# A change to a kernel

A Trainium2 kernel in raw Bass. Each change is traced through the code before it is run; then its result is given, and at the end why.

## The inputs

The reference program's inputs, by name, type and shape:

~~~text
L0_attn_hidden_states: float32 [2, 512, 256]
L0_attn_Wq: float32 [256, 2048]
L0_attn_Wk: float32 [256, 2048]
L0_attn_Wv: float32 [256, 2048]
L0_attn_Wo: float32 [2048, 256]
L0_attn_bo: float32 [256]
L0_ffn_router_w: float32 [256, 8]
L0_ffn_gate_w: float32 [8, 256, 256]
L0_ffn_up_w: float32 [8, 256, 256]
L0_ffn_down_w: float32 [8, 256, 256]
L0_ffn_shared_gate_w: float32 [256, 256]
L0_ffn_shared_up_w: float32 [256, 256]
L0_ffn_shared_down_w: float32 [256, 256]
L1_attn_Wqkv: float32 [256, 384]
L1_attn_bqkv: float32 [384]
L1_attn_Wo: float32 [256, 256]
L1_attn_bo: float32 [256]
L1_ffn_router_w: float32 [256, 8]
L1_ffn_gate_w: float32 [8, 256, 256]
L1_ffn_up_w: float32 [8, 256, 256]
L1_ffn_down_w: float32 [8, 256, 256]
L1_ffn_shared_gate_w: float32 [256, 256]
L1_ffn_shared_up_w: float32 [256, 256]
L1_ffn_shared_down_w: float32 [256, 256]
~~~

## The kernel

This version passes the check below. Parts that the changes do not touch are left out, as marked.

~~~python
from contextlib import ExitStack
import concourse.bass as bass
from concourse import mybir
F32 = mybir.dt.float32
F32R = mybir.dt.float32r
BF16 = mybir.dt.bfloat16
I32 = mybir.dt.int32
U32 = mybir.dt.uint32
ALU = mybir.AluOpType
ACT = mybir.ActivationFunctionType
AX = mybir.AxisListType
P = 128
B, S, D = 2, 512, 256
NT = B * S // P
TB = S // P
KC = D // P
# ... lines 17 to 36 left out
NQ, NKV, HD = 32, 8, 8
GH = NQ // NKV
QKV = HD * (NQ + 2 * NKV)
KEND = HD * (NQ + NKV)
HW = 32
NKT = B * NKV // GH
# ... lines 43 to 45 left out
NG = B * NKV
SCALE = float(1.0 / HD ** 0.5)
def build(nc, a, out):
    ctx = ExitStack()
    with ctx:
        def sem(name):
            return ctx.enter_context(nc.semaphore(name))
        def at(name, shape, dt, where):
# ... lines 54 to 59 left out
            assert where[0] <= LIMIT, (name, where[0], LIMIT, here[0])
# ... lines 61 to 65 left out
        x = at("x", [P, NT, D], F32, here)
        in_xn = [here[0]]
        xn_id = at("xn_id", [P, NT, D + 2], F32, here)
        xn = xn_id[:, :, 0:D]
        in_xT = [here[0]]
        xT = at("xT", [P, KC, B * S], F32, here)
        in_y, l1_in_y = [here[0]], [here[0]]
        y = at("y", [P, NT, D], F32, here)
        ident = at("ident", [P, P], F32, here)
# ... lines 75 to 98 left out
        bo0 = at("bo0", [P, D], F32, here)
        bo1 = at("bo1", [P, D], F32, here)
        zeros = at("zeros", [P, D], F32, here)
        router = [at(f"router{l}", [P, KC, 32], F32, here) for l in range(2)]
        shared_gu = at("shared_gu", [P, KC, 2 * F], F32, here)
        shared_d = at("shared_d", [P, FC, D], F32, here)
# ... lines 105 to 107 left out
        xn_hi = at("xn_hi", [P, NT, D], F32R, l0)
        xn_lo = at("xn_lo", [P, NT, D], F32R, l0)
        wk_f, wq_f, wv_f = (at(n, [P, KC, SL], F32, l0) for n in ("wk_f", "wq_f", "wv_f"))
        wo_f = at("wo_f", [P, CH, D], F32, l0)
# ... lines 112 to 119 left out
        kvo_hi = [at(f"kvo_hi{b}", [P, CH, D], F32R, l0) for b in range(B)]
        kvo_lo = [at(f"kvo_lo{b}", [P, CH, D], F32R, l0) for b in range(B)]
# ... lines 122 to 131 left out
        w_d = at("w_d", [P, E, FC, D], F32, me)
        l1 = [me[0]]
        y_shared = at("y_shared", [P, NT, D], F32, me)
        xg = [at(f"xg{i}", [P, D + 2], F32, me) for i in range(NXG)]
# ... lines 136 to 139 left out
        yr = [at(f"yr{i}", [P, D], F32, me) for i in range(4)]
# ... lines 141 to 159 left out
        pr = [at(f"pr{i}", [P, GH, S], F32, l1) for i in range(3)]
# ... lines 161 to 165 left out
        ks = [at(f"ks{b}", [P, TB, NKV, HW], F32, l1) for b in range(B)]
        vals = at("vals", [P, NT, NKV, VW], F32, l1)
# ... lines 168 to 170 left out
        wo1 = at("wo1", [P, KC, D], F32, l1)
        mx = [at(f"mx{i}", [P, TB, GH], F32, l1) for i in range(2)]
        mr = [at(f"mr{i}", [P, TB, GH], F32, l1) for i in range(2)]
        mp = at("mp", [P, MAXN, TB * GH], BF16, l1)
        dn = at("dn", [P, TB, GH], F32, l1)
        taken = [at(f"taken{i}", [P, TB, GH, HD + 1], F32, l1) for i in range(2)]
        over, minus = (at(n, [P, TB, GH, 1], F32, l1) for n in ("over", "minus"))
        qT1 = [at(f"qT1_{i}", [P, S], F32R, l1_in_y) for i in range(2)]
        qT2 = [at(f"qT2_{i}", [P, S], F32R, l1_in_y) for i in range(2)]
        psum = ctx.enter_context(nc.psum_tensor("psum", [P, 8 * 512], F32))
        ps = [psum[:, i * 512:(i + 1) * 512] for i in range(8)]
        sorted_x = [nc.dram_tensor(f"sorted_x{l}", [SORTED, D + 2], F32).ap() for l in range(2)]
        routed_y = [nc.dram_tensor(f"routed_y{l}", [SORTED + B * S, D], F32).ap() for l in range(2)]
# ... lines 184 to 206 left out
        y_ready = sem("y_ready")
# ... lines 208 to 230 left out
        s1_made, max_read, max_ready = sem("s1_made"), sem("max_read"), sem("max_ready")
        s2_made, exp_ready = sem("s2_made"), sem("exp_ready")
        av_done, oT_ready, att_ready = sem("av_done"), sem("oT_ready"), sem("att_ready")
        att_taken, att_chain = sem("att_taken"), sem("att_chain")
        attT_made, proj_made = sem("attT_made"), sem("proj_made")
        att0_copied, att1_copied = sem("att0_copied"), sem("att1_copied")
# ... lines 237 to 256 left out
        PRODUCTS = [x_ for x_ in STREAM if x_[1][0] != "OUT"]
        BY_ACT = [x_ for x_ in PRODUCTS if x_[1][0] in ("K", "G", "Q", "KVO")]
        BY_DVE = [x_ for x_ in PRODUCTS if x_[1][0] in ("K", "S", "KV", "N", "KVO", "BC")]
# ... lines 260 to 266 left out
        def bank(s, n):
            return ps[PRODUCTS.index((s, n)) % BANKS]
        acc = [[ps[4 + 2 * b + i] for i in range(2)] for b in range(B)]
# ... lines 270 to 323 left out
        def pad_rows(sp, l):
            n = SORTED // P
            rows = sorted_x[l].rearrange("(r p) d -> p r d", p=P)
            load(sp, rows[:, :, 0:D], zeros[:].unsqueeze(1).to_broadcast([P, n, D]), zeroed)
            sp.dma_start(rows[:, :, D:D + 2], pad_no[:].bitcast(F32), allow_slow_non_contiguous=True).then_inc(zeroed, 16)
# ... lines 329 to 344 left out
        def sp_moe(sp, l):
# ... lines 346 to 355 left out
            if l == 0:
                load(sp, wqkv_in[:], a["L1_attn_Wqkv"].rearrange("(c p) n -> p c n", p=P), l1_loaded)
                load(sp, bqkv_in[:], a["L1_attn_bqkv"].partition_broadcast(P), l1_loaded)
                load(sp, wo1[:], a["L1_attn_Wo"].rearrange("(c p) n -> p c n", p=P), l1_loaded)
# ... lines 360 to 371 left out
        def gpsimd_program(pool):
# ... lines 373 to 388 left out
            link(g.memset(ident[:], 0.0))
            g.affine_select(out=ident[:], in_=ident[:], compare_op=ALU.not_equal, fill=1.0, base=0,
# ... lines 391 to 436 left out
        def order_heads(pool):
# ... lines 438 to 440 left out
            for to, src in rows:
                for s_ in range(2):
                    cols = slice(s_ * NQ // 2 * HD, (s_ + 1) * NQ // 2 * HD)
                    g.tensor_copy(to[:, cols].rearrange("p (h r d) -> p r h d", r=GH, d=HD),
                                  src[:, cols].rearrange("p (r h d) -> p r h d", r=GH, d=HD)).then_inc(l1_ordered, 1)
                g.tensor_copy(to[:, NQ * HD:], src[:, NQ * HD:]).then_inc(l1_ordered, 1)
        L1_ORDERED = 3 * (KC + 1)
        def pool_l0(pool, link, weight_lo):
            g = nc.gpsimd
            for half in range(2):
                sl = slice(half * TB, (half + 1) * TB)
                pool.wait_ge(split_hi, half + 1)
                g.tensor_tensor(xn_lo[:, sl], xn[:, sl], xn_hi[:, sl].bitcast(F32), ALU.subtract).then_inc(split_lo, 1)
# ... lines 454 to 483 left out
        def pool_moe(pool, l):
            g = nc.gpsimd
            g.iota(xn_id[:, :, D:D + 1].bitcast(U32), pattern=[[P, NT], [0, 1]], base=SORTED,
# ... lines 487 to 489 left out
            for half in range(2):
# ... lines 491 to 493 left out
                g.tensor_scalar(xn_id[:, sl, D + 1:D + 2], half_score[:, sl].unsqueeze(2), 0.5, 0.5, ALU.mult,
# ... lines 495 to 500 left out
            for r in range(NR):
                pool.wait_ge(yr_ready[l], NSF + r + 1)
                g.indirect_dma_start(routed_y[l][:, :], bass.IndirectOffsetOnAxis(
                    ap=xg[r % NXG][:, D:D + 1].bitcast(U32), axis=0), yr[r % 4][:], None).then_inc(yr_stored[l][r % 4], 16)
# ... lines 505 to 507 left out
        def vector_program(dve):
# ... lines 509 to 514 left out
            def mark(ins):
                count[0] += 1
                ins.then_inc(dve_chain, 1)
            def settle():
                dve.wait_ge(dve_chain, count[0])
            dve.wait_ge(consts, 4)
            by_row = ident[:].rearrange("p (t q r) -> p r t q", t=TB, r=NORMS)
            v.tensor_reduce(pick_q[:], by_row[:, :, :, 0:2], AX.X, ALU.add).then_inc(const_casts, 1)
            v.tensor_reduce(lo_rows4[:], ident[:].rearrange("p (t r) -> p t r", t=TB)[:, :, NORMS:2 * NORMS], AX.X,
# ... lines 524 to 532 left out
            def tile_stats(src, t):
                mark(v.bn_stats(stat[:, t, :], src[:, t, :]))
            def close_stats(of, half):
                settle()
                sl = slice(half * TB, (half + 1) * TB)
                for t in range(half * TB, (half + 1) * TB):
                    mark(v.bn_aggr(mv[:, t, :], stat[:, t, :]))
                settle()
                v.tensor_scalar(var[of][:, sl], mv[:, sl, 1], EPS, None, ALU.add).then_inc(var_ready[of], 1)
                v.tensor_scalar(nmean[of][:, sl], mv[:, sl, 0], -1.0, None, ALU.mult).then_inc(var_ready[of], 1)
            def y_tiles(p, tiles, make_y):
                for t in tiles:
                    make_y(t)
                for t in tiles:
                    dve.wait_ge(y_ready, p * NT + t + 1)
                    tile_stats(y, t)
            sums_from = [0, 0]
            def sum_x(p, half):
                sums_from[half] = count[0]
                dve.wait_ge(rstd_ready[1], 2 * (2 * p + half) + 1)
                if p:
                    dve.wait_ge(x_summed, (p - 1) * NT + (half + 1) * TB)
                for t in range(half * TB, (half + 1) * TB):
                    ins = v.scalar_tensor_tensor(x[:, t, :], y[:, t, :], rstd[1][:, t:t + 1], x[:, t, :],
                                                 ALU.mult, ALU.add)
                    if p == BLOCKS - 1:
# ... lines 559 to 572 stand in the diff
                    v.tensor_scalar(xn[:, t, :], x[:, t, :], mv[:, t, 0:1], rstd[0][:, t:t + 1], ALU.subtract,
                                    ALU.mult).then_inc(xn_ready[half], 1)
            def round_x(half):
                sl = slice(half * TB, (half + 1) * TB)
                dve.wait_ge(xn_ready[half], TB)
                v.tensor_copy(xn_hi[:, sl], xn[:, sl]).then_inc(split_hi, 1)
            def turn_lo(i):
                dve.wait_ge(xT_ready, i + 1)
                cols = slice(i * 256, (i + 1) * 256)
                v.tensor_tensor(xT_lo[:, :, cols], ps[4 + i][:].rearrange("p (c n) -> p c n", c=KC),
                                xT_hi[:, :, cols].bitcast(F32), ALU.subtract).then_inc(xT_lo_ready, 1)
            for half in range(2):
                for t in range(half * TB, (half + 1) * TB):
                    dve.wait_ge(x_loaded[t // 2], 16)
                    tile_stats(x, t)
                close_stats(0, half)
# ... lines 589 to 594 left out
            def l0_y(t):
                dve.wait_ge(out_done, t // 2 + 1)
                v.tensor_tensor(y[:, t, :], acc[t // TB][t % TB // 2][:, t % 2 * D:(t % 2 + 1) * D], bo0[:],
                                ALU.add).then_inc(y_ready, 1)
            def first_batch(i):
                if i == 1:
                    dve.wait_ge(small_loaded, SMALL)
                    y_tiles(0, (0, 1), l0_y)
                elif i == 2:
                    y_tiles(0, (2, 3), l0_y)
                    close_stats(1, 0)
                elif i == 3:
                    close_x(0, 0)
            dve_l0(dve, link, mark, settle, first_batch)
            for pair in ((4, 5), (6, 7)):
                y_tiles(0, pair, l0_y)
            close_stats(1, 1)
            close_x(0, 1)
            moe_y = dve_moe(dve, link, 0, normalise_x)
            y_tiles(1, range(0, 2), moe_y)
            y_tiles(1, range(2, 4), moe_y)
            close_stats(1, 0)
            y_tiles(1, range(4, 6), moe_y)
            close_x(1, 0)
# ... lines 619 to 626 stand in the diff
            close_x(2, 1)
            moe_y = dve_moe(dve, link, 1, normalise_x)
            for half in range(2):
                for t in range(half * TB, (half + 1) * TB, 2):
                    y_tiles(3, (t, t + 1), moe_y)
                close_stats(1, half)
            for half in range(2):
                sum_x(3, half)
        def dve_l0(dve, link, mark, settle, first_batch):
            v = nc.vector
            def q_low(s, b, j):
                dve.wait_ge(q_hi_ready, (s * B + b) * CH + j + 1)
                v.tensor_tensor(q_lo[b][:, j], q[b][:, j], q_hi[b][:, j].bitcast(F32), ALU.subtract).then_inc(q_lo_ready, 1)
            for s, n in BY_DVE:
# ... lines 641 to 652 left out
                if kind == "K":
                    if s:
                        dve.wait_ge(ksum_ready, (s - 1) * B + b + 1)
                    ins = v.scalar_tensor_tensor(k_lo[b][:, i], pt[:], 0.0, k_hi[b][:, i].bitcast(F32),
                                                 ALU.max, ALU.subtract)
                elif kind == "S":
                    sums = pt[:].rearrange("p (j m) -> p j m", j=CH)[:, :, 0:2]
                    for part in range(2):
                        ins = v.tensor_tensor(nk[b][:].rearrange("p (j m) -> p j m", j=CH)[:, :, part * NORMS:part * NORMS + 2], sums,
                                              same_head[:, 0:P:HC].unsqueeze(1).to_broadcast([P, CH, 2]), ALU.mult)
                        if part == 0:
                            mark(ins)
                elif kind == "KV":
                    for h in range(2):
# ... lines 667 to 669 left out
                        if h == 0:
                            mark(ins)
# ... lines 672 to 682 left out
                elif kind == "KVO":
                    ins = v.tensor_tensor(kvo_lo[b][:, 2 * i:2 * i + 2], pt[:].rearrange("p (j m) -> p j m", j=2),
                                          kvo_hi[b][:, 2 * i:2 * i + 2].bitcast(F32), ALU.subtract)
                else:
                    ins = v.tensor_tensor(q[b][:, i], q[b][:, i], pt[:], ALU.mult)
# ... lines 688 to 695 left out
        def dve_moe(dve, link, l, normalise_x):
            v = nc.vector
            def gated(u):
# ... lines 699 to 702 left out
                up = ps[2 + u % 2][:, F:2 * F]
                if r is None:
                    ins = v.tensor_tensor(h[u % 2][:], sg[u % 2][:], up, ALU.mult)
                else:
                    ins = v.scalar_tensor_tensor(h[u % 2][:], up, xg[r % NXG][:, D + 1:D + 2], sg[u % 2][:], ALU.mult, ALU.mult)
                ins.then_inc(h_ready[l], 1)
            def take_down(u):
# ... lines 710 to 714 left out
                v.tensor_copy(dst, ps[6 + u % 2][:, 0:D]).then_inc(yr_ready[l], 1)
            def complete(t):
                v.tensor_scalar(x[:, t, :], x[:, t, :], shift[1][:, t:t + 1], None, ALU.add).then_inc(x_summed, 1)
            def copy_logits(half):
                dve.wait_ge(logits_made[l], 2 * half + 1)
                v.tensor_copy(lgT[half][0:HC, :], ps[LOGIT_BANK[half]][0:HC, 0:2 * P]).then_inc(lgT_ready[l], 1)
            def choose(half):
                sl = slice(half * TB, (half + 1) * TB)
                lg = ps[LOGIT_BANK[half]][:, 2 * P:3 * P].rearrange("p (i j m) -> p j i m", i=2, j=2)[:, :, :, 0:E]
# ... lines 724 to 733 left out
            def slots(half):
                sl = slice(half * TB, (half + 1) * TB)
                dve.wait_ge(rank_made[l], half + 1)
                link(v.tensor_tensor(place[:, sl], ps[RANK_BANK[half]][:, 0:TB * E].rearrange("p (t e) -> p t e", e=E),
# ... lines 738 to 749 left out
            v.tensor_copy(cnt[:], ps[RANK_BANK[1]][:, TB * E:(TB + 1) * E]).then_inc(rank_read[l], 1)
# ... lines 751 to 782 left out
            def moe_y(t):
                if t % 2 == 0:
                    dve.wait_ge(gathered[l][t // 2], 16)
                v.tensor_tensor(y[:, t, :], y[:, t, :], y_shared[:, t, :], ALU.add).then_inc(y_ready, 1)
            return moe_y
        def scalar_program(act):
            def turn(p, i):
                act.wait_ge(xT_made, 4 * p + i + 1)
                cols = slice(i * 256, (i + 1) * 256)
                dst = xT_hi if p == 0 else xT
                nc.scalar.activation(dst[:, :, cols], ps[TURN_X[p][i]][:].rearrange("p (c n) -> p c n", c=KC),
                                     ACT.Copy).then_inc(xT_ready, 1)
            def weight_hi(n, s):
# ... lines 796 to 800 left out
                nc.scalar.activation(hi[:], full[:], ACT.Copy).then_inc(w_hi_ready[n], 1)
            def normalise(p, half):
                act.wait_ge(rstd_ready[0], 2 * (2 * p + half + 1))
                for t in range(half * TB, (half + 1) * TB):
                    nc.scalar.activation(xn[:, t, :], x[:, t, :], ACT.Identity, bias=shift[0][:, t:t + 1],
# ... lines 806 to 821 left out
            for s, n in PRODUCTS:
                kind, b, i = n
                pt = bank(s, n)
                if (s, n) in BY_ACT:
# ... lines 826 to 830 left out
                    elif kind == "G":
                        nc.scalar.activation(kx[:, i], pt[:], ACT.Copy).then_inc(act_done, 1)
# ... lines 833 to 836 left out
                    else:
                        nc.scalar.activation(kvo_hi[b][:, 2 * i:2 * i + 2],
                                             pt[:].rearrange("p (j m) -> p j m", j=2), ACT.Copy).then_inc(act_done, 1)
                elif kind == "BC":
                    act.wait_ge(dve_done, dve_through(s, n))
                    nc.scalar.activation(q_hi[b][:, i], q[b][:, i], ACT.Copy).then_inc(q_hi_ready, 1)
# ... lines 843 to 860 left out
        def put(act, to, value):
            src = (zeros, ones)[value]
            nc.scalar.activation(to, src[:, 0:1].unsqueeze(2).to_broadcast([P, to.shape[1], to.shape[2]]),
                                 ACT.Copy).then_inc(l1_consts, 1)
        def l1_padding(act, n):
            heads = "p t h w -> p (t h) w"
            if n == 0:
                act.wait_ge(consts, N_CONSTS)
            if n < 2:
                put(act, qs[n][:, :, :, MAXAT:HW].rearrange(heads), 0)
            elif n < 4:
                put(act, vals[:, (n - 2) * TB:(n - 1) * TB, :, HD + 1:VW].rearrange(heads), 0)
            elif n < 6:
                put(act, ks[n - 4][:, :, :, MAXAT + MAXN:HW].rearrange(heads), 0)
                put(act, ks[n - 4][:, :, :, MAXAT:MAXAT + MAXN].rearrange(heads), 1)
            elif n == 6:
                put(act, vals[:, :, :, HD:HD + 1].rearrange(heads), 1)
        def act_moe(act, l, turn):
            def silu(u):
# ... lines 880 to 883 left out
                kw = {} if r is None else dict(scale=xg[r % NXG][:, D + 1:D + 2])
                nc.scalar.activation(sg[u % 2][:], ps[2 + u % 2][:, 0:F], ACT.Silu, **kw).then_inc(silu_ready[l], 1)
            def copy_h(u):
# ... lines 887 to 889 left out
                nc.scalar.activation(hT[u % 2][:], ps[4 + u % 2][:, 0:F].rearrange("p (c n) -> p c n", c=FC),
                                     ACT.Copy).then_inc(hT_ready[l], 1)
            def copy_rows(r):
# ... lines 893 to 895 left out
                nc.scalar.activation(xgT[r % 2][:], ps[r % 2][:, 0:D].rearrange("p (c n) -> p c n", c=KC),
                                     ACT.Copy).then_inc(xgT_ready[l], 1)
# ... lines 898 to 902 left out
            nc.scalar.activation(lgT[0][0:HC, :], ps[LOGIT_BANK[0]][0:HC, 0:2 * P], ACT.Copy).then_inc(lgT_ready[l], 1)
# ... lines 904 to 928 left out
        def tensor_program(pe):
            mm = nc.tensor.matmul
            def turn_x(p, parts):
                if p == 0:
                    pe.wait_ge(consts, 4)
                for i in parts:
# ... lines 935 to 937 left out
                    for t in (2 * i, 2 * i + 1):
                        pe.wait_ge(xn_ready[t // TB], TB * p + t % TB + 1)
                        for c in range(KC):
                            last = nc.tensor.transpose(ps[bank_no][:, c * 256 + t % 2 * P:c * 256 + (t % 2 + 1) * P],
                                                       xn[:, t, c * P:(c + 1) * P], ident[:])
                    last.then_inc(xT_made, 1)
            pe_l0(pe, turn_x)
            keep_warm(10, 0)
            pe_moe(pe, 0, turn_x)
            pe.wait_ge(y_ready, NT + 1)
            keep_warm(25, 2)
            pe.wait_ge(var_ready[0], 10)
            keep_warm(5, 2)
            pe_l1(pe, turn_x)
            pe_moe(pe, 1, turn_x)
        def keep_warm(n, bank_no):
            for _ in range(n):
                nc.tensor.matmul(ps[bank_no][:, 0:P], ident[:], ident[:], start=True, stop=True)
        def pe_l0(pe, turn_x):
            mm = nc.tensor.matmul
            turn_x(0, range(2))
            def out_mm(s, b, t, j):
                o = acc[b][t // 2][:, t % 2 * D:(t % 2 + 1) * D]
# ... lines 961 to 964 left out
            for s, n in STREAM:
# ... lines 966 to 1009 left out
                elif kind == "S":
                    pe.wait_ge(ksum_ready, s * B + b + 1)
                    for j in range(CH):
                        last = mm(pt[:, j * P:(j + 1) * P], ksum[b][:, j * P:(j + 1) * P], ones[:], start=True, stop=True)
                elif kind == "KV":
                    pe.wait_ge(w_loaded["v"], 16 * (s + 1))
                    pe.wait_ge(act_done, act_through(s, ("G", b, KC - 1)))
                    for j in range(CH):
                        for c in range(KC):
                            for h in range(2):
                                ch = slice(j * P + h * HC, j * P + (h + 1) * HC)
                                last = mm(pt[h * HC:(h + 1) * HC, j * HC:(j + 1) * HC], wv_f[:, c, ch], kx[:, c, ch],
                                          start=(c == 0), stop=(c == KC - 1), skip_group_check=True)
                elif kind == "N":
                    pe.wait_ge(dve_done, dve_through(s, ("S", b, 0)))
                    pe.wait_ge(act_done, act_through(s, ("Q", b, CH - 1)))
                    for j in range(CH):
                        for t in range(TB):
                            last = mm(pt[t * 32:(t + 1) * 32, 0:P], nk[b][:, j * 32:(j + 1) * 32],
                                      q[b][:, j, t * P:(t + 1) * P], start=(j == 0), stop=(j == CH - 1),
                                      skip_group_check=True)
                elif kind == "KVO":
                    pe.wait_ge(w_loaded["o"], 16 * (s + 1))
                    pe.wait_ge(dve_done, dve_through(s, ("KV", b, 0)))
                    for j in (2 * i, 2 * i + 1):
                        last = mm(pt[:, j % 2 * D:(j % 2 + 1) * D], kv[b][:, j], wo_f[:, j], start=True, stop=True)
                else:
# ... lines 1037 to 1039 left out
                    last = mm(pt[:], pick_r[:, i], rec2[b][:], start=True, stop=True)
                last.then_inc(product, 1)
        def pe_moe(pe, l, turn_x):
            mm = nc.tensor.matmul
# ... lines 1044 to 1046 left out
            def logits(half):
                for j in (2 * half, 2 * half + 1):
                    pe.wait_ge(xT_ready, 4 * p + j + 1)
                    for c in range(KC):
                        last = mm(ps[LOGIT_BANK[half]][j % 2 * 32:(j % 2 + 1) * 32, 0:2 * P], router[l][:, c],
                                  xT[:, c, j * 2 * P:(j + 1) * 2 * P], start=(c == 0), stop=(c == KC - 1),
                                  skip_group_check=True)
                last.then_inc(logits_made[l], 1)
            def turn_logits(half):
                pe.wait_ge(lgT_ready[l], half + 1)
                for i in range(2):
                    last = nc.tensor.transpose(ps[LOGIT_BANK[half]][:, 2 * P + i * HC:2 * P + (i + 1) * HC],
                                               lgT[half][0:HC, i * P:(i + 1) * P], ident[0:HC, 0:HC])
                last.then_inc(logits_made[l], 1)
            def rank_cols(t):
                half = min(t, NT - 1) // TB
                return ps[RANK_BANK[half]][:, (t - half * TB) * E:(t - half * TB + 1) * E]
            def earlier_ranks():
                for t in range(TB, NT + 1):
                    for j in range(TB):
                        mm(rank_cols(t), onesb[:], hot[:, j], start=(t == TB and j == 0), stop=False,
                           skip_group_check=True)
            def ranks(half):
                pe.wait_ge(hot_ready[l], half + 1)
                for t in range(half * TB, (half + 1) * TB):
                    for j in range(half * TB, t):
                        mm(rank_cols(t), onesb[:], hot[:, j], start=(j == 0 and not half), stop=False, skip_group_check=True)
                    last = mm(rank_cols(t), below[:], hot[:, t], start=(t == 0), stop=True, skip_group_check=True)
                if half:
                    for j in range(TB, NT):
                        last = mm(rank_cols(NT), onesb[:], hot[:, j], start=False, stop=(j == NT - 1),
                                  skip_group_check=True)
                last.then_inc(rank_made[l], 1)
            def gate_up(u):
# ... lines 1081 to 1083 left out
                if r is None:
                    if u == 0:
                        pe.wait_ge(shared_w[l], 48)
                    if l and u < 2:
                        pe.wait_ge(y_ready, 2 * NT + TB + 1 + u)
                    t = shared_tile(u)
                    pe.wait_ge(xT_ready, 4 * p + t // 2 + 1)
                    for c in range(KC):
                        last = mm(ps[2 + u % 2][:], xT[:, c, t * P:(t + 1) * P], shared_gu[:, c],
                                  start=(c == 0), stop=(c == KC - 1))
                else:
# ... lines 1095 to 1097 left out
                    for c in range(KC):
                        last = mm(ps[2 + u % 2][:], xgT[r % 2][:, c], w_gu[:, bass.ds(experts[r], 1), c, :],
                                  start=(c == 0), stop=(c == KC - 1))
                last.then_inc(gu_made[l], 1)
            def turn_h(u):
# ... lines 1103 to 1105 left out
                for c in range(FC):
                    last = nc.tensor.transpose(ps[4 + u % 2][:, c * P:(c + 1) * P], h[u % 2][:, c * P:(c + 1) * P], ident[:])
                last.then_inc(hT_made[l], 1)
            def turn_rows(r):
# ... lines 1110 to 1112 left out
                for c in range(KC):
                    last = nc.tensor.transpose(ps[r % 2][:, c * P:(c + 1) * P], xg[r % NXG][:, c * P:(c + 1) * P], ident[:])
                last.then_inc(xgT_made[l], 1)
            def down(u):
# ... lines 1117 to 1122 left out
                for c in range(FC):
                    w = shared_d[:, c] if r is None else w_d[:, bass.ds(experts[r], 1), c, :]
                    last = mm(ps[6 + u % 2][:, 0:D], hT[u % 2][:, c], w, start=(c == 0), stop=(c == FC - 1))
# ... lines 1126 to 1145 left out
                    for u in downs_at(i):
                        down(u)
                if i < NU:
                    gate_up(i)
                if i != NU - 1:
                    turn_h(i - 1)
                for r in rows_at_unit(i):
                    if r == 0:
                        pe.wait_ge(expert_ready[l], 2)
                    experts[r] = pe.value_load(expert[0:1, r:r + 1], min_val=0, max_val=E - 1)
                    turn_rows(r)
                if i != NU - 1:
                    for u in downs_at(i):
                        down(u)
# ... lines 1160 to 1166 stand in the diff
        HEADS2 = (2, 3, 0, 1)
        AV_BANK, TURN_BANK = 6, 7
        def s2_no(d, j):
# ... lines 1170 to 1182 stand in the diff
        TURNS = FIRST + [x_ for c_ in range(END) for x_ in turns_at(c_)]
        BY_READER = {"act": [x_ for x_ in TURNS if x_[0] != "o"], "dve": [x_ for x_ in TURNS if x_[0] == "o"]}
        def turn_no(what):
            return TURNS.index(what) + 1
        LATE_O = (STEPS - 12) // TB
        TAIL_BANKS = (5, 3, 4, 7)
        bank_of, used_before, user = {}, {}, {}
        def give(banks, count, items):
            for item in items:
                bank_of[item] = banks[count[0] % len(banks)]
                used_before[item] = user.get(bank_of[item])
                user[bank_of[item]] = item
# ... lines 1195 to 1212 stand in the diff
            return AV_BANK if item == FIRST[0] else TURN_BANK
        def att_of(n):
            b, half, h_ = n // NKV, n % NKV // GH, n % GH
            return xn[:, b * TB:(b + 1) * TB, :].rearrange("p t (s r h d) -> p t s r h d", s=2, r=GH,
                                                           d=HD)[:, :, half, :, h_, :]
        def s1_bank(c, j):
            return ps[bank_no(("s1", c * GH + j))]
        def s2_bank(d, j):
            return ps[bank_no(("s2", s2_no(d, j)))]
        def wait_bank(pe, item):
            if used_before[item] is None:
                return
            kind, n = used_before[item]
            if kind == "s1":
                pe.wait_ge(max_read, n + 1)
            elif kind == "s2":
                pe.wait_ge(exp_ready, n + 1)
            else:
                wait_read(pe, used_before[item])
        def wait_read(eng, what):
            if what[0] == "o":
                eng.wait_ge(att_taken, BY_READER["dve"].index(what) + 1)
            else:
                eng.wait_ge(turn_copied, BY_READER["act"].index(what) + 1)
# ... lines 1237 to 1242 left out
        def stack_hi(eng, b, t, kind):
            tile, n, at_, first = (qs, NQ, Q_AT, 0) if kind == "q" else (ks, NKV, K_AT, NQ * HD)
            dst = places(tile, b, t, at_).bitcast(F32R)
            src = heads_of(qkv[:, b * TB + t, first:first + n * HD]).unsqueeze(2).to_broadcast([P, n, 2, HD])
            if eng is nc.scalar:
                return eng.activation(dst, src, ACT.Copy)
            return eng.tensor_copy(dst, src)
        def stack_lo(eng, b, t, kind):
            tile, n, first, hi, lo = (qs, NQ, 0, 0, 2) if kind == "q" else (ks, NKV, NQ * HD, 0, 1)
# ... lines 1252 to 1254 left out
        def act_l1(act, normalise, turn_copy, complete):
            def copy_turn(what):
                kind, n = what
                act.wait_ge(turned, turn_no(what))
                dst = kT[n] if kind == "k" else (qT1 if kind == "q1" else qT2)[n % 2]
                nc.scalar.activation(dst[:], ps[bank_no(what)], ACT.Copy).then_inc(turn_copied, 1)
# ... lines 1261 to 1267 left out
            for what in FIRST:
                copy_turn(what)
            normalise(2, 1)
            for c in range(END):
                d = c - LAG
                if c == 2:
                    turn_copy(2, 2)
                    turn_copy(2, 3)
                    complete(1)
                n = (c - 12) // TB if c % TB == 0 and c >= 12 else -1
                if 0 <= n < NG:
                    act.wait_ge(av_done, (n + 1) * TB)
                    nc.scalar.activation(oT[:], ps[AV_BANK], ACT.Copy).then_inc(oT_ready, 1)
                if d >= 3 and d < STEPS:
                    act.wait_ge(av_done, d - 2)
                for i, j in enumerate(HEADS2):
                    if i == (2 if c < STEPS else 0):
                        for what in turns_at(c):
                            if what[0] != "o":
                                copy_turn(what)
# ... lines 1288 to 1297 stand in the diff
            for t in range(TB):
                pool.wait_ge(q_hi_made[0], t + 1)
                stack_lo(g, 0, t, "q").then_inc(q_stacked[0], 1)
            def values(b):
                tiles = slice(b * TB, (b + 1) * TB)
                g.tensor_copy(vals[:, tiles, :, 0:HD],
                              qkv[:, tiles, KEND:QKV].rearrange("p t (g d) -> p t g d", d=HD)).then_inc(vals_ready, 1)
            values(0)
            def second_batch(t):
                pool.wait_ge(qkv_ready, TB + t + 1)
                stack_hi(g, 1, t, "k").then_inc(k_hi_made[1], 1)
                stack_hi(g, 1, t, "q").then_inc(q_hi_made[1], 1)
                pool.wait_ge(k_hi_made[1], t + 1)
                stack_lo(g, 1, t, "k").then_inc(k_stacked[1], 1)
# ... lines 1312 to 1314 left out
            def divide(n):
                pool.wait_ge(att_taken, n + 1)
# ... lines 1317 to 1319 left out
                g.tensor_tensor(att_of(n), taken[n % 2][:, :, :, 0:HD], over[:].to_broadcast([P, TB, GH, HD]),
                                ALU.mult).then_inc(att_ready, 1)
            for n in range(NG):
# ... lines 1323 to 1326 left out
                bb, gg = n // NKV, n % NKV
                pool.wait_ge(max_read, (n + 1) * TB * GH)
# ... lines 1329 to 1335 left out
                g.tensor_copy(qs[bb][:, :, gg * GH:(gg + 1) * GH, MAXAT:MAXAT + MAXN],
                              mp[:].rearrange("p i (t h) -> p t h i", h=GH)).then_inc(max_ready, 1)
                if n >= 3:
                    divide(n - 3)
        def pe_l1(pe, turn_x):
            mm = nc.tensor.matmul
            pe.wait_ge(l1_ordered, L1_ORDERED)
            def project_qkv(t):
# ... lines 1344 to 1346 left out
                for c in range(KC):
                    last = mm(ps[QKV_BANK[t]][:, 0:QKV], xT[:, c, t * P:(t + 1) * P], wqkv[:, c],
                              start=(c == 0), stop=(c == KC - 1))
                last.then_inc(qkv_made, 1)
            def turn(what):
                n = TURNS.index(what)
                if what in bank_of:
                    wait_bank(pe, what)
# ... lines 1355 to 1358 left out
                into = ps[bank_no(what)]
                kind, i = what
                b, u = divmod(i, 2 if kind == "k" else NKV)
                if kind == "o":
                    pe.wait_ge(oT_ready, i + 1)
# ... lines 1364 to 1369 left out
                for t in range(TB):
                    if kind == "o":
                        src = oT[:, t * P:(t + 1) * P]
                    elif kind == "k":
                        src = ks[b][:, t, GH * u:GH * (u + 1), :].rearrange("p h w -> p (h w)")
                    else:
                        src = qs[b][:, t, GH * u:GH * (u + 1), :].rearrange("p h w -> p (h w)")
                    last = nc.tensor.transpose(into[:, t * P:(t + 1) * P], src, ident[:])
                last.then_inc(turned, 1)
            def scores1(c, i):
                n, t = c // TB, c % TB
                if t == 0 and i == 0:
                    wait_read(pe, ("q1", n))
                    wait_read(pe, ("k", n // GH))
                for j in (2 * i, 2 * i + 1):
                    wait_bank(pe, ("s1", c * GH + j))
                    rows = slice(j * HW, (j + 1) * HW)
                    mm(s1_bank(c, j), qT1[n % 2][rows, t * P:(t + 1) * P], kT[n // GH][rows, :], start=True,
                       stop=True).then_inc(s1_made, 1)
            def scores2(d, i):
# ... lines 1390 to 1394 left out
                for j in HEADS2[2 * i:2 * i + 2]:
                    wait_bank(pe, ("s2", s2_no(d, j)))
                    rows = slice(j * HW, (j + 1) * HW)
                    mm(s2_bank(d, j), kT[n // GH][rows, kc * P:(kc + 1) * P], qT2[n % 2][rows, :], start=True,
                       stop=True).then_inc(s2_made, 1)
            def weigh(d, half):
                n, kc = d // TB, d % TB
                pe.wait_ge(exp_ready, (d + 1) * GH)
                if half == 0 and kc == 0:
                    pe.wait_ge(vals_ready, n // NKV + 1)
                    if n == 0:
                        pe.wait_ge(qkv_ready, NT)
                    if n:
                        pe.wait_ge(oT_ready, n)
                cols = slice(half * S // 2, (half + 1) * S // 2)
                for j in range(GH):
                    last = mm(ps[AV_BANK][j * VW:(j + 1) * VW, cols], vals[:, n // NKV * TB + kc, n % NKV // GH * GH + j, :], pr[d % 3][:, j, cols],
                              start=(kc == 0 and half == 0), stop=(kc == TB - 1), skip_group_check=True)
# ... lines 1413 to 1445 stand in the diff
            pe.wait_ge(qkv_ready, TB)
            keep_warm(3, 3)
            turn(FIRST[0])
            keep_warm(4, 3)
            turn(FIRST[1])
            for c in range(END):
                d = c - LAG
                if c == 2:
                    turn_x(2, range(2, 4))
                if c < STEPS:
                    scores1(c, 0)
                if c < QKV_AT:
                    keep_warm(2, 3)
                if c >= STEPS:
                    for what in turns_at(c):
                        if what[0] != "o":
                            turn(what)
                if 0 <= d < STEPS:
                    scores2(d, 0)
                    if c >= STEPS:
                        scores2(d, 1)
# ... lines 1467 to 1480 stand in the diff
                if 0 <= d < STEPS and c < STEPS:
                    scores2(d, 1)
                if QKV_AT <= c < QKV_AT + TB:
                    project_qkv(TB + c - QKV_AT)
                if 0 <= d - 2 < STEPS:
                    if (d - 2) % TB == 0:
                        weigh(d - 2, 0)
                    weigh(d - 2, 1)
                if 0 <= c - PROJ_AT < TB:
# ... lines 1490 to 1501 stand in the diff
            def take(t):
                dve.wait_ge(qkv_made, t + 1)
                v.tensor_tensor(qkv[:, t, :], ps[QKV_BANK[t]][:, 0:QKV], bqkv[:], ALU.add).then_inc(qkv_ready, 1)
            def key_lo(t):
                dve.wait_ge(k_hi_made[0], t + 1)
                stack_lo(v, 0, t, "k").then_inc(k_stacked[0], 1)
            for t in range(TB):
                take(t)
                if t:
                    key_lo(t - 1)
            key_lo(TB - 1)
            def maximum(c, j):
                n, t = c // TB, c % TB
                dve.wait_ge(s1_made, c * GH + j + 1)
                if t == 0 and j == 0 and n >= 2:
                    dve.wait_ge(max_ready, n - 1)
                v.tensor_reduce(mx[n % 2][:, t, j:j + 1], s1_bank(c, j), AX.X, ALU.max, negate=True).then_inc(max_read, 1)
            def outputs(n):
                dve.wait_ge(turned, turn_no(("o", n)))
                o = ps[bank_no(("o", n))].rearrange("p (t h w) -> p t h w", t=TB, h=GH)
                if n < LATE_O:
                    if n >= 2:
                        dve.wait_ge(att_ready, n - 1)
                    v.tensor_copy(taken[n % 2][:], o[:, :, :, 0:HD + 1]).then_inc(att_taken, 1)
                else:
                    link(v.reciprocal(dn[:], o[:, :, :, HD]))
                    v.tensor_tensor(att_of(n), o[:, :, :, 0:HD], dn[:].unsqueeze(3).to_broadcast([P, TB, GH, HD]),
                                    ALU.mult).then_inc(att_taken, 1)
            def l1_y(t):
                dve.wait_ge(proj_made, t + 1)
                v.tensor_tensor(y[:, t, :], PROJ_BANK[t][:, 0:D], bo1[:], ALU.add).then_inc(y_ready, 1)
            def copy_att(t):
                dve.wait_ge(attT_made, t + 1)
# ... lines 1535 to 1553 stand in the diff
                    y_tiles(2, (c - PROJ_AT - 1,), l1_y)
                if c == PROJ_AT + TB:
# ... lines 1556 to 1561 stand in the diff
            sync_program(eng)
        @block.gpsimd
        def _(eng):
            gpsimd_program(eng)
        @block.vector
        def _(eng):
            vector_program(eng)
        @block.scalar
        def _(eng):
            scalar_program(eng)
        @block.tensor
        def _(eng):
            tensor_program(eng)
_INS = ['L0_attn_hidden_states', 'L0_attn_Wq', 'L0_attn_Wk', 'L0_attn_Wv', 'L0_attn_Wo', 'L0_attn_bo',
        'L0_ffn_router_w', 'L0_ffn_gate_w', 'L0_ffn_up_w', 'L0_ffn_down_w', 'L0_ffn_shared_gate_w',
# ... lines 1577 to 1579 left out
def kernel(**inputs):
# ... lines 1581 to 1589 left out
    out = nc.dram_tensor("out_x", (B, S, D), F32, kind="ExternalOutput").ap()
# ... lines 1591 to 1593 left out
~~~

## The check

Each version is built for the chip and then run in the instruction-level simulator with its race detector on. The run must end, and the outputs must be finite and agree with the reference within bounds. A version can fail by a data race, a semaphore race, a deadlock, NaN or inf, wrong values, a read of memory that it has not written, or a refusal by the build. The simulator fills memory that was never written with NaN and refuses most reads of bytes that still belong to an earlier tile.

## Change 1, to the kernel above

~~~diff
--- before.py
+++ after.py
@@ -559,14 +559,14 @@
                         ins.then_inc(last_summed, 1)
                     else:
                         mark(ins)
-            def stats_x(half):
-                for i in range(TB):
+            def stats_x(half, tiles):
+                for i in tiles:
                     dve.wait_ge(dve_chain, sums_from[half] + i + 1)
                     tile_stats(x, half * TB + i)
-                close_stats(0, half)
             def close_x(p, half):
                 sum_x(p, half)
-                stats_x(half)
+                stats_x(half, range(TB))
+                close_stats(0, half)
             def normalise_x(p, half):
                 dve.wait_ge(rstd_ready[0], 2 * (2 * p + half) + 1)
                 for t in range(half * TB, (half + 1) * TB):
@@ -619,8 +619,9 @@
             y_tiles(1, range(6, 8), moe_y)
             close_stats(1, 1)
             close_x(1, 1)
-            l1_y = dve_l1(dve, link, mark, settle, y_tiles, close_stats, sum_x)
-            stats_x(0)
+            l1_y = dve_l1(dve, link, mark, settle, y_tiles, close_stats, sum_x, stats_x)
+            stats_x(0, range(2, TB))
+            close_stats(0, 0)
             for t in range(TB, NT):
                 y_tiles(2, (t,), l1_y)
             close_stats(1, 1)
@@ -1160,7 +1161,6 @@
         STEPS = NG * TB
         LAG = 6
         PROJ_AT = STEPS
-        PROJ_BANK = [ps[2]] * TB + [ps[i] for i in (2, 3, 5, 6)]
         QKV_BANK = (4, 5, 6, 7, 3, 4, 6, 6)
         QKV_AT = 3
         DVE_BANKS, ACT_BANKS = (0, 1, 2, 5), (3, 4, 7)
@@ -1170,13 +1170,13 @@
             return d * GH + HEADS2.index(j)
         def turns_at(c):
             if c % TB == 0:
-                what = [("q1", c // TB + 1)] + ([("o", (c - 12) // TB)] if c >= STEPS else [])
+                what = [("q1", c // TB + 1), ("o", (c - 12) // TB)]
             elif c % TB == 1:
                 what = [("q2", (c - 5) // TB)]
             elif c % TB == 3:
                 what = [("k", (c + 5) // 16 if (c + 5) % 16 == 0 else NG)]
             else:
-                what = [("o", (c - 14) // TB)] if c < STEPS else []
+                what = []
             return [x_ for x_ in what if 0 <= x_[1] < (NKT if x_[0] == "k" else NG)]
         END = STEPS + LAG + 3
         FIRST = [("k", 0), ("q1", 0)]
@@ -1195,18 +1195,17 @@
                 count[0] += 1
         for_dve, for_act, for_tail = [0], [0], [0]
         for c_ in range(END):
-            new = [x_ for x_ in turns_at(c_)]
-            late = [x_ for x_ in new if x_[0] == "o" and c_ >= STEPS]
-            if c_ < STEPS:
-                S1 = [("s1", c_ * GH + j) for j in range(GH)]
-                give(DVE_BANKS, for_dve, S1[:2] + [x_ for x_ in new if x_[0] == "o"] + S1[2:])
+            outs = [x_ for x_ in turns_at(c_) if x_[0] == "o"]
+            heads = [x_ for x_ in turns_at(c_) if x_[0] != "o"]
             S2 = [("s2", s2_no(c_ - LAG, j)) for j in HEADS2] if LAG <= c_ < STEPS + LAG else []
             if c_ < STEPS:
-                turns_ = [x_ for x_ in new if x_[0] != "o"] if c_ >= LAG else []
-                give(ACT_BANKS, for_act, S2[:2] + turns_ + S2[2:])
+                give(DVE_BANKS, for_dve, [("s1", c_ * GH + j) for j in range(GH)] + outs)
+                give(ACT_BANKS, for_act, S2[:2] + (heads if c_ >= LAG else []) + S2[2:])
             else:
-                give(TAIL_BANKS, for_tail, [x_ for x_ in new if x_[0] != "o"] + S2 + late)
-        SPARE = [i for i in ACT_BANKS if all(bank_of[("o", n)] != i for n in range(LATE_O, NG))][0]
+                give(TAIL_BANKS, for_tail, heads + S2 + outs)
+        FIRST_HALF_AT = STEPS + TB + 1
+        LAST_TURN_AT = STEPS + LAG + 2
+        PROJ_BANK = [ps[2]] * TB + [ps[i] for i in (2,) + TAIL_BANKS if i != bank_of[("o", NG - 1)]]
         def bank_no(item):
             if item in bank_of:
                 return bank_of[item]
@@ -1288,10 +1287,13 @@
                     if 0 <= d < STEPS:
                         act.wait_ge(s2_made, s2_no(d, j) + 1)
                         nc.scalar.activation(pr[d % 3][:, j], s2_bank(d, j), ACT.Exp, scale=SCALE).then_inc(exp_ready, 1)
-            for t in range(TB, NT):
-                act.wait_ge(attT_made, t + 1)
-                nc.scalar.activation(xT[:, :, t * P:(t + 1) * P],
-                                     ps[t][:, 0:D].rearrange("p (c n) -> p c n", c=KC), ACT.Copy).then_inc(att1_copied, 1)
+                if c == FIRST_HALF_AT:
+                    act.wait_ge(attT_made, TB + 1)
+                    nc.scalar.activation(xT[:, 0, TB * P:NT * P], ps[0][:], ACT.Copy).then_inc(att1_copied, 1)
+            for i in range(2):
+                act.wait_ge(attT_made, TB + 2 + i)
+                nc.scalar.activation(xT[:, 1, (TB + 2 * i) * P:(TB + 2 * i + 2) * P],
+                                     ps[1][:, 2 * i * P:(2 * i + 2) * P], ACT.Copy).then_inc(att1_copied, 1)
         def pool_l1_loop(pool, link):
             g = nc.gpsimd
             pool.wait_ge(l1_consts, L1_CONSTS)
@@ -1413,33 +1415,43 @@
                 if half:
                     last.then_inc(av_done, 1)
             def turn_att(t):
-                if t < TB:
-                    pe.wait_ge(att_taken, LATE_O)
-                    pe.wait_ge(att_ready, NKV)
-                    pe.wait_ge(max_read, GH * STEPS)
-                    if t >= 2:
-                        pe.wait_ge(att0_copied, t - 1)
-                    into = ps[t % 2]
-                else:
-                    pe.wait_ge(att_taken, NG)
-                    pe.wait_ge(att_ready, LATE_O)
-                    into = ps[t]
+                pe.wait_ge(att_taken, LATE_O)
+                pe.wait_ge(att_ready, NKV)
+                pe.wait_ge(max_read, GH * STEPS)
+                if t >= 2:
+                    pe.wait_ge(att0_copied, t - 1)
                 for c in range(KC):
-                    last = nc.tensor.transpose(into[:, c * P:(c + 1) * P], xn[:, t, c * P:(c + 1) * P], ident[:])
+                    last = nc.tensor.transpose(ps[t % 2][:, c * P:(c + 1) * P], xn[:, t, c * P:(c + 1) * P], ident[:])
                 last.then_inc(attT_made, 1)
             def project(t):
-                if t < TB:
-                    pe.wait_ge(att0_copied, t + 1)
-                    if t:
-                        pe.wait_ge(y_ready, 2 * NT + t)
-                else:
-                    pe.wait_ge(att1_copied, t - TB + 1)
-                    if t == TB:
-                        pe.wait_ge(y_ready, 2 * NT + TB)
+                pe.wait_ge(att0_copied, t + 1)
+                if t:
+                    pe.wait_ge(y_ready, 2 * NT + t)
                 for c in range(KC):
                     last = mm(PROJ_BANK[t][:, 0:D], xT[:, c, t * P:(t + 1) * P], wo1[:, c],
                               start=(c == 0), stop=(c == KC - 1))
                 last.then_inc(proj_made, 1)
+            def turn_half(c, tiles):
+                pe.wait_ge(att0_copied, TB)
+                if c == 0:
+                    pe.wait_ge(att_ready, NKV + GH)
+                else:
+                    pe.wait_ge(att_ready, LATE_O)
+                    pe.wait_ge(att_taken, NG)
+                for t in tiles:
+                    last = nc.tensor.transpose(ps[c][:, (t - TB) * P:(t - TB + 1) * P], xn[:, t, c * P:(c + 1) * P], ident[:])
+                last.then_inc(attT_made, 1)
+            def project_half(t, c):
+                if c == 0:
+                    pe.wait_ge(exp_ready, GH * STEPS)
+                    pe.wait_ge(att_taken, NG - 1)
+                    pe.wait_ge(y_ready, 2 * NT + TB)
+                    pe.wait_ge(att1_copied, 1)
+                else:
+                    pe.wait_ge(att1_copied, 2 + (t - TB) // 2)
+                last = mm(PROJ_BANK[t][:, 0:D], xT[:, c, t * P:(t + 1) * P], wo1[:, c], start=(c == 0), stop=(c == 1))
+                if c:
+                    last.then_inc(proj_made, 1)
             turn_x(2, range(2))
             for t in range(TB):
                 project_qkv(t)
@@ -1467,14 +1479,12 @@
                 if 0 <= d - 2 < STEPS and (d - 2) % TB:
                     weigh(d - 2, 0)
                 for what in turns_at(c):
-                    if c < STEPS:
+                    if what[0] != "o" and c < STEPS:
                         turn(what)
                 if c < STEPS:
                     scores1(c, 1)
                 for what in turns_at(c):
-                    if what[0] == "o" and c >= STEPS:
-                        if what[1] == NG - 1:
-                            keep_warm(2, SPARE)
+                    if what[0] == "o":
                         turn(what)
                 if c < QKV_AT:
                     keep_warm(2, 3)
@@ -1490,12 +1500,19 @@
                     turn_att(c - PROJ_AT)
                 if 1 <= c - PROJ_AT <= TB:
                     project(c - PROJ_AT - 1)
-            keep_warm(4, SPARE)
+                if c == FIRST_HALF_AT:
+                    turn_half(0, range(TB, NT))
+                if c == LAST_TURN_AT - 1:
+                    for t in range(TB, TB + 2):
+                        project_half(t, 0)
+                if c == LAST_TURN_AT:
+                    for t in range(TB + 2, NT):
+                        project_half(t, 0)
+            for t in range(TB, NT, 2):
+                turn_half(1, range(t, t + 2))
             for t in range(TB, NT):
-                turn_att(t)
-            for t in range(TB, NT):
-                project(t)
-        def dve_l1(dve, link, mark, settle, y_tiles, close_stats, sum_x):
+                project_half(t, 1)
+        def dve_l1(dve, link, mark, settle, y_tiles, close_stats, sum_x, stats_x):
             v = nc.vector
             dve.wait_ge(l1_ordered, L1_ORDERED)
             dve.wait_ge(l1_consts, L1_CONSTS)
@@ -1535,19 +1552,14 @@
                 v.tensor_copy(xT[:, :, t * P:(t + 1) * P],
                               ps[t % 2][:, 0:D].rearrange("p (c n) -> p c n", c=KC)).then_inc(att0_copied, 1)
             for c in range(END):
-                now = [n for kind, n in turns_at(c) if kind == "o"]
+                n = (c - 12) // TB if c % TB == 0 and c >= 12 else -1
                 if c < STEPS:
-                    maximum(c, 0)
-                    maximum(c, 1)
-                    for n in now:
-                        outputs(n)
-                    maximum(c, 2)
-                    maximum(c, 3)
+                    for j in range(GH):
+                        maximum(c, j)
                 if QKV_AT <= c < QKV_AT + TB:
                     take(TB + c - QKV_AT)
-                if c >= STEPS:
-                    for n in now:
-                        outputs(n)
+                if 0 <= n < NG:
+                    outputs(n)
                 if 0 <= c - PROJ_AT < TB:
                     copy_att(c - PROJ_AT)
                 if 1 <= c - PROJ_AT <= TB:
@@ -1556,6 +1568,7 @@
                     close_stats(1, 0)
                 if c == PROJ_AT + TB + 1:
                     sum_x(2, 0)
+                    stats_x(0, range(2))
             return l1_y
         @block.sync
         def _(eng):
~~~

### Trace

1. Hunks in order.
   - `stats_x` takes tiles; `close_stats(0, half)` moves to its callers.
   - After `dve_l1`, only tiles 2 and 3 of half 0 get statistics.
   - The old `PROJ_BANK` (2,3,5,6 for tiles 4..7) goes.
   - `turns_at` puts "o" at c%4==0.
   - Bank assignment becomes S1 then outs; a new `PROJ_BANK` is derived, and `SPARE` goes.
   - ACT copies the second batch by channel half: `ps[0]` at c==69, then two halves of `ps[1]`.
   - PE gets `turn_half` and `project_half`. The waits of the removed t>=TB branches were `att_taken` NG, `att_ready` LATE_O, `att1_copied` and `y_ready` 2*NT+TB.
   - The PE loop issues "o" turns after `scores1(c, 1)`; the keep_warm calls on SPARE go.
   - The DVE loop does four maxima, then `outputs(n)`; `stats_x(0, range(2))` runs at c==69.

2. Constants. NT=8, TB=4, GH=4, NG=16, STEPS=64, LAG=6, END=73, LATE_O=13. FIRST_HALF_AT=69, LAST_TURN_AT=72.

3. Statistics. `sums_from[0]` is set in `sum_x(2, 0)` before its four marked sums. `stats_x(0, range(2))` waits for counts +1 and +2; tiles 2 and 3 wait for +3 and +4. DVE is the only incrementer shown, in order, and `close_stats` begins with `settle()`. Every tile is covered once before `bn_aggr`, so this closes.

4. Turns. "o" n stands at c=12+4n: 0 at 12, 12 at 60, 13 at 64, 14 at 68, 15 at 72. TURNS lists q1 before o. PE issues heads first and o later in the step, both below 64 and from 64 on. The `turned` numbers therefore match.

5. Does the earlier o turn deadlock? At c=12 PE needs `oT_ready` 1. ACT starts c=12 with `av_done` 4, and `weigh(3)` was issued at PE c=11. ACT's copy does not need later PE work. At c=72, `av_done` 64 comes from `weigh(63)` at c=71. No cycle.

6. DVE banks. At c=12 the five items go to four banks, so o takes the bank of s1 j=0 of the same step and `wait_bank` needs that `max_read`. DVE does that maximum before `outputs`. The next user of the bank, s1 j=3 at c=13, waits on `att_taken`, which DVE gives at step 12. `outputs(n)` needs `att_ready` n-1, that is `divide(n-2)` in Pool iteration n+1, which needs maxima through step 4n+7. These precede step 4n+12. Closed.

7. Tail banks (5,3,4,7).
   - c=64 takes indices 0..4, with o13 in 5.
   - c=65 takes 5..9 (q2 15 plus four s2); c=66 takes 10..13; c=67 takes 14..17.
   - c=68 takes 18..22, with o14 at 22, bank 4.
   - c=69 takes 23..26; o15 is 27, bank 7.

   `PROJ_BANK` for tiles 4..7 is therefore 2,5,3,4. Eight entries exist.

8. `turn_half(0, ...)` at c=69 writes all 512 columns of `ps[0]`. `pe.wait_ge(att0_copied, TB)` covers the last reads of banks 0 and 1. `att_ready` 12 means divides 0..11; n=8..11 have half 0, which is columns 0:128 of batch 1. The later writes of n=12..15 fall in columns 128:256. ACT waits for `attT_made` 5 before its copy into `xT[:, 0, 512:1024]`, and the shapes agree at [128,512].

9. `project_half(t, 0)`: exp_ready 256, att_taken 15 (o14 in bank 4 read), y_ready 20 (bank 2 read) and att1_copied 1 cover all four banks. Nothing shown starts a group in 2,5,3,4 before the c=1 half, so the split accumulation keeps its bits. At c=71 the required ACT copy comes from step 69, so there is no cycle.

10. `turn_half(1, ...)` is called twice after the loop:
    `for t in range(TB, NT, 2): turn_half(1, range(t, t + 2))`.
    Trip one writes `ps[1][:, 0:256]` and raises attT_made to 6. Trip two writes `ps[1][:, 256:512]` and raises it to 7. ACT at i=0 has `act.wait_ge(attT_made, TB + 2)`, i.e. 6, then reads `ps[1][:, 0:256]`.
    Does anything hold PE's second pair of transposes until that read ends? Its waits are att0_copied 4, att_ready 13 and att_taken 16, all satisfied by trip one. No `att1_copied` wait stands between the trips; the first is in `project_half(TB, 1)`, issued after both. Nor does ACT wait for 7 before reading.
    So a PE write and a ScalarE read of one bank, on all 128 partitions, are unordered. The columns are disjoint, but the Trainium skill's PSUM page says a different address in the same bank and quadrant still collides and must be guarded by bank. This question stays open and becomes a fault.

11. Could in-order PE hide it? PE order only sequences trip one before trip two. ACT is released exactly at trip one's completion, when trip two's transposes are next on the queue. The overlap is the expected schedule.

12. A later writer of the new banks: layer 1's `gate_up(1)` writes `ps[3]` after `pe.wait_ge(y_ready, 2 * NT + TB + 1 + u)`, i.e. 22, which is `l1_y(5)`. Formerly tile 5 sat in bank 3; now tile 6 does, and its read gives y_ready 23. The printed wait no longer covers bank 3. The order of the unit loop and of the normalisation ahead of it is left out, so this one is only possible. `gate_up(0)` on bank 2 with 21 still matches tile 4.

13. Operands: the transposes and copies are fp32, the PSUM operands belong to PE and ACT, and each matmul writes 256 columns. No new allocation, so no space question. Values would be right if the accesses were ordered.

14. Weighing. The certain fault is met first: on bank 1, the ACT copy of columns 0:256 against PE transposes into 256:512, with no semaphore between them. The stale y_ready count for bank 3 is a second, later race of the same kind. No deadlock and no unwritten read were found. The forecast is a data race reported as a PSUM bank conflict.

Verdict before the run: it fails with a data race (chance of passing: 13 in 100).

### Result

The version failed with a data race.

~~~text
PsumBankConflict: PSUM bank conflict (core 0): Activation READ(psum) and the earlier PE WRITE(psum) both use PSUM bank 1, partitions 0-31, and nothing orders them: the earlier instruction is PE instruction #2919 and engine Activation is only synchronized with PE instructions through #2917.
Prior Instruction I-9744 :  PE Matmult out=[dt.float32@psum_set+896:[[4096, 128], [1, 128]]] in=[dt.float32@ident_53_set:[[128, 128], [1, 128]], dt.float32@xn_id_50_set+1934:[[2064, 128], [1, 128]]] start_tensor_calc=True stop_tensor_calc=True is_transpose=True tile_size=(128, 128) tile_position=(0, 0)  update:S[attT_made]++1
Current Instruction I-4625 : ACT Activation wait:S[attT_made]>=6 out=[dt.float32@xT_51_set+1536:[[2048, 128], [1, 256]]] in=[dt.float32@psum_set+512:[[4096, 128], [1, 256]], 0, 1, 0] func=ActivationFunctionType.Copy  update:S[att1_copied]++1
~~~

## Trying a fix

Step 10 found it: Activation's `attT_made` >= 6 covers PE instruction #2917, while #2919 transposes into bank 1, byte 896. Put the second pair in bank 0, already released by `att1_copied` 1. Step 12's bank 3 slip is cured by returning tile 5 there.

~~~diff
--- before.py
+++ after.py
@@ -1206,5 +1206,5 @@
         FIRST_HALF_AT = STEPS + TB + 1
         LAST_TURN_AT = STEPS + LAG + 2
-        PROJ_BANK = [ps[2]] * TB + [ps[i] for i in (2,) + TAIL_BANKS if i != bank_of[("o", NG - 1)]]
+        PROJ_BANK = [ps[2]] * TB + [ps[i] for i in (2, 3, 5, 4, 7) if i != bank_of[("o", NG - 1)]]
         def bank_no(item):
             if item in bank_of:
@@ -1294,5 +1294,5 @@
                 act.wait_ge(attT_made, TB + 2 + i)
                 nc.scalar.activation(xT[:, 1, (TB + 2 * i) * P:(TB + 2 * i + 2) * P],
-                                     ps[1][:, 2 * i * P:(2 * i + 2) * P], ACT.Copy).then_inc(att1_copied, 1)
+                                     ps[1 - i][:, 2 * i * P:(2 * i + 2) * P], ACT.Copy).then_inc(att1_copied, 1)
         def pool_l1_loop(pool, link):
             g = nc.gpsimd
@@ -1440,5 +1440,6 @@
                     pe.wait_ge(att_taken, NG)
                 for t in tiles:
-                    last = nc.tensor.transpose(ps[c][:, (t - TB) * P:(t - TB + 1) * P], xn[:, t, c * P:(c + 1) * P], ident[:])
+                    into = ps[c * (1 - (t - TB) // 2)]
+                    last = nc.tensor.transpose(into[:, (t - TB) * P:(t - TB + 1) * P], xn[:, t, c * P:(c + 1) * P], ident[:])
                 last.then_inc(attT_made, 1)
             def project_half(t, c):
~~~

The first pair stays in bank 1 and the second goes to bank 0, which PE reuses only after `project_half(TB, 0)` waited for `att1_copied` 1. Counts and columns stay. Tiles 4 to 7 use banks 2, 3, 5, 4, so `y_ready` 21 and 22 fit `gate_up` again. The remaining risk is tile 7 in bank 4: the left-out `TURN_X` and `LOGIT_BANK` could name that bank before DVE has read it. A pass is likely. Chance of passing: 80 in 100.

The patched version failed with a data race.

~~~text
PsumBankConflict: PSUM bank conflict (core 0): PE WRITE(psum) and the earlier DVE READ(psum) both use PSUM bank 4, partitions 0-31, and nothing orders them: the earlier instruction is DVE instruction #767 and engine PE is only synchronized with DVE instructions through #760. Two engines may not access one 2048-byte PSUM bank within the same 32-partition quadrant at the same time, reads included and whether or not their bytes overlap (here partitions 0-127 on DVE and 0-31 on PE): the bank is one single-ported RAM per partition and the hardware does not arbitrate. On trn2 the NEFF runs to completion and NRT reports TRAINIUM_NC_ERROR_TYPE_PSUM_COLLISION (NRT_EXEC_COMPLETED_WITH_ERR, code 1004), a colliding read can return corrupted data and a colliding Activation or DVE write is mostly dropped; measured for every pairing of a PE write, an Activation read or write and a DVE read or write in one block, clean across quadrants and across banks. Order the two with a semaphore wait, or put them on different banks. (neuron-cc's scheduler fences such pairs, in a pass concourse does not run; Til
~~~

### A second try, on top of the first

The first fault is gone; one that it hid now shows. The message, cut at its end, sets a PE write to partitions 0-31 of bank 4 against DVE instruction #767, with PE synchronized through #760. `logits(0)` writes rows 0:32 first, so `LOGIT_BANK[0]` is likely 4. The derived list gives tile 7 bank 4, which `l1_y(7)` reads. Each `l1_y` is followed by one `bn_stats`, so #761, #763, #765 and #767 fit tiles 4 to 7; #760 precedes them all. The first patch moved tiles 5 and 6 only. Tile 7 needs its former bank, 6, whose later users passed with it. At c=72 `turn(("o", 15))` has waited for `oT_ready` 16, hence for the last `weigh` and Activation's copy, before `project_half(7, 0)`. A `y_ready` 24 wait in `logits` would hold layer 1 back.

~~~diff
--- before.py
+++ after.py
@@ -1206,5 +1206,5 @@
         FIRST_HALF_AT = STEPS + TB + 1
         LAST_TURN_AT = STEPS + LAG + 2
-        PROJ_BANK = [ps[2]] * TB + [ps[i] for i in (2, 3, 5, 4, 7) if i != bank_of[("o", NG - 1)]]
+        PROJ_BANK = [ps[2]] * TB + [ps[i] for i in (2, 3, 5, 6)]
         def bank_no(item):
             if item in bank_of:
~~~

Tiles 4 to 7 use banks 2, 3, 5, 6 again, the map that passed with layer 1's users. Bank 6 is free once PE has seen `oT_ready` 16, earlier in step 72. Banks 0 and 1 are released by `att1_copied` 3, bank 7 by `att_taken` 16, and bank 4 by `exp_ready` 256 and `att_taken` 15. The open group in bank 6 meets no other start. What remains is a left-out count that the new turn schedule outdates. Chance of passing: 90 in 100.

The patched version passed the check.

The run confirms both moves together, not each alone; it was not run on a chip. The patch cures the faults: the second pair leaves bank 1 for bank 0, whose reader PE has already waited for, and tile 7 leaves bank 4. It gives up the derived `PROJ_BANK`. A layer 1 `y_ready` 24 wait before `logits(0)` was another place. "byte 896" is false: 896 counts float32 elements. `LOGIT_BANK[0]` as 4 was a guess at left-out lines, as was bank 3's slip.

## Why change 1 failed

Disjoint columns do not separate two engines. The message, and the PSUM page of the Trainium skill, decide by bank and 32-partition quadrant. Before the change each tile of the second batch had a bank of its own in `turn_att`, `into = ps[t]`, so a copy of one tile never met the transposes of the next.

The second fault follows the same rule between DVE and a later phase of PE. Moving a result to another bank also moves the read that the bank's next writer has to wait for. `PROJ_BANK` formerly ended in bank 6, which kept the read of tile 7 away from layer 1's early writes.

A chip would be harmed where the accesses overlap: the PSUM page measures `PSUM_COLLISION` (status 1004) and wrong data for a colliding read.

The trace in hindsight. The forecast was right for the first message. Step 10 decided it and holds.

The chain was incomplete. Step 7 derives banks 2, 5, 3, 4 rightly, and step 9 checks who used them earlier. Only step 12 asks who uses them next, and it stops at `gate_up` in banks 2 and 3. The first try's run showed the conflict at tile 7's bank 4, which the same question asked of every moved tile would have raised, though the value of `LOGIT_BANK` is left out.

Step 14 overstates: it calls the bank 3 count a second race, where step 12 had shown it only to be possible. No run tested that count: both tries put tile 5 back in bank 3, so the patched version has tiles 4 and 5 in banks 2 and 3, which the waits for 21 and 22 match.

To carry over. When a change packs the results of several separately signalled groups of PE writes into the same PSUM bank and quadrants, check that the reader released by the first group finishes before PE starts the next group there; disjoint columns do not separate them, another bank or other quadrants do. When it moves results to other banks, check each bank's next writer, in the following phase too, against the wait that covers the new reader.
